# A change to a kernel

A Trainium2 kernel in raw Bass. Each change is traced through the code before it is run; then its result is given, and at the end why.

## The inputs

The reference program's inputs, by name, type and shape:

~~~text
x: float32 [4, 1024, 256]
ctx_1024: float32 [4, 77, 256]
mask_BxS_ff1: float32 [4, 1024]
mask_BxS2_ik0: int32 [4, 77]
L0_xattn_Ws: float32 [256, 256]
L0_xattn_W: float32 [256, 256]
L0_xattn_w: float32 [256, 1]
L0_xattn_b: float32 [1, 256]
L0_xattn_Wcw: float32 [1, 256]
L0_xattn_bcw: float32 [1]
L0_xattn_Wcb: float32 [1, 256]
L0_xattn_bcb: float32 [1]
L0_ffn_gate: float32 [256, 8]
L0_ffn_W1: float32 [8, 256, 1024]
L0_ffn_b1: float32 [8, 1024]
L0_ffn_W2: float32 [8, 1024, 256]
L0_ffn_b2: float32 [8, 256]
L0_ffn_Ws1: float32 [256, 1024]
L0_ffn_bs1: float32 [1024]
L0_ffn_Ws2: float32 [1024, 256]
L0_ffn_bs2: float32 [256]
~~~

## The kernel

This version passes the check below. Parts that the changes do not touch are left out, as marked.

~~~python
from contextlib import ExitStack
import concourse.bass as bass
from concourse import mybir
F32 = mybir.dt.float32
F32R = mybir.dt.float32r
BF16 = mybir.dt.bfloat16
I32 = mybir.dt.int32
U32 = mybir.dt.uint32
ALU = mybir.AluOpType
ACT = mybir.ActivationFunctionType
AX = mybir.AxisListType
P = 128
BANK = 512
EPS = 1e-5
NEG = 1e30
PAD = -3.0e38
CAP_FACTOR = 1.0
MIN_CAP = 8
RSQRT_MAGIC = 1597463007.0
FIRST_BIT = 29
BASE, TOP = 16512, 229344
EARLY_PAIR, LATE_SPLIT = 8, 8
FIRST_DIRECT = (4, 3, 3, 3, 2, 2, 2, 2)
AHEAD = 3
LAG = 2
LIST_FILL = (2, 3)
SPLIT_TERMS = ((1, 0), (0, 1), (0, 0))
ROUTE_PLACES = FIRST_BIT + 1 + 4
def tanh_blocks(B, UPB, C, T, G):
    rows = -(-T // G)
    blocks = []
    def block(units, k):
        pieces = [(r, G * k + r, c) for r in range(G) if G * k + r < T for c in range(C)]
        if len(units) == 1 or len(pieces) <= G:
            blocks.append((units, k, pieces))
        else:
            for c in range(C):
                blocks.append((units, k, [p for p in pieces if p[2] == c]))
# ... lines 39 to 53 left out
def direct_pieces(n, units, pieces):
    if n < len(FIRST_DIRECT):
        return FIRST_DIRECT[n]
    if len(units) > 1:
        return 1 if n % 3 == 0 and len(pieces) > 2 else 0
    return 1
def work_order(blocks, B, UPB, C, M, J, E, XB, NH):
    UNITS = B * UPB
    LAST = len(blocks)
    va, vb = UNITS - 2, UNITS - 1
    passes = len(SPLIT_TERMS) * C
    order, slots = [], {}
    starts = [min(n for n in range(LAST) if UPB * bb in blocks[n][0]) for bb in range(B)]
    ends_at = {v: max(n for n in range(LAST) if v in blocks[n][0]) for v in range(UNITS)}
    def at_slots(base, places, stages):
        for place, steps in zip(places, stages, strict=True):
            slots.setdefault(base + place, []).extend(steps)
    def pre(v):
        return [[("x_stats", v)], [("x_guess", v), ("x_newton", v)], [("x_norm", v)], [("x_turn", v, c) for c in range(C)],
                [("x_turned", v, c) for c in range(C)], *[[("project", v, co)] for co in range(C)],
                *[[("feat", v, co)] for co in range(C)]]
    def tail(v):
        return [[("rho_out", v)], [("rho_turn", v)], [("att_shift", v)], [("att_exp", v)], [("weigh", v, 0)],
                [("weigh", v, 1), ("gate_in", v)], [("gates", v)], [("y_guess", v), ("y_newton", v)],
                [("y_norm", v), ("store_xn2", v)], [("y_turn", v, c) for c in range(C)],
                *[[("y_turned", v, c)] for c in range(C)], [("whole", v)], [("logits", v)],
                [("logits_out", v), ("logits_turn", v)], [("logits_shift", v)]]
    def probs_of(v):
        return [[("logits_exp", v)], [("router", v)]]
    def down_ends(v):
        steps = [("down_end", v, half) for half in range(2)]
        steps.append(("store_out", v))
        if v + XB < UNITS:
            steps.append(("load_x", v + XB))
        return steps
# ... lines 89 to 106 left out
        before = starts[bb - 1]
# ... lines 108 to 119 left out
        begin, step = (starts[bb] + 15, 2.0) if bb + 1 < B else (starts[bb] + 14, 1.6)
# ... lines 121 to 126 left out
    def add(n):
        order.append(("add", n))
# ... lines 129 to 140 left out
    def fill(n=1):
        for _ in range(n):
            if filler:
                order.extend(filler.pop(0))
    def late_ffn(v):
        steps = []
        for m in range(M + 1):
            if m < M:
                steps.append([("up", v, m, 0, passes), ("gelu", v, m)])
            if m > 0:
                steps += [[("down", v, m - 1, 0, J // 2)], [("down", v, m - 1, J // 2, J)]]
        steps.append(down_ends(v))
        return steps
    filler += late_ffn(va) + late_ffn(vb)
    def split(ex):
        return [step for name in ("w1", "w2") for step in (("split_hi", name, ex), ("split_lo", name, ex))]
    end = tail(vb)
    end[7] = [("y_guess", vb), ("y_newton_last", vb)]
    order += [*end[0], *end[1], *end[2], ("att_exp", vb), ("logits_exp", va), *end[4], *end[5], *end[6], ("router", va), *end[7]]
# ... lines 160 to 165 left out
    order += [("exp_again",), *end[12], *end[14], *end[15], ("logits_exp", vb)]
    fill(1)
    order += [("router", vb)]
    order += [("values",), ("load_expert", 0), *split(0), ("load_expert", 1)]
    for hf in range(NH):
        order += [("probs_turn", hf), ("probs_out", hf)]
    for bit in range(FIRST_BIT, -1, -1):
# ... lines 173 to 185 left out
    for ex in range(2):
        order.append(("mark", ex))
        fill(LIST_FILL[ex])
        for q in range(4):
            order += [("mark_slots", ex, q), ("list", ex, q)]
        order += [("listed", ex), ("fold", ex), ("folded", ex), ("gather", ex)]
    order.append(("load_b2",))
    def turn_gathered(ex):
        return [step for c in range(C) for step in (("g_turn", ex, c), ("g_hi", ex, c), ("g_lo", ex, c))]
    def up(ex, m):
        return [("e_up", ex, m), ("e_gelu", ex, m), ("e_hi", ex, m), ("e_lo", ex, m)]
    fill(len(filler))
    order += turn_gathered(0)
    for m in range(LAG):
        order += up(0, m)
    order += split(1)
    for ex in range(E):
        for m in range(M):
            ahead = m + LAG
            if ahead < M:
                order += up(ex, ahead)
            elif ex + 1 < E:
                order += up(ex + 1, ahead - M)
            order.append(("e_down", ex, m))
            if m == 0 and ex + 2 < E:
                order += [("load_expert", ex + 2), ("mark", ex + 2)]
            if m < 4 and ex + 2 < E:
                order.append(("mark_slots", ex + 2, m))
            if m == 2 and ex + 1 < E:
                order += turn_gathered(ex + 1)
            if m == 4 and ex + 2 < E:
                order += [("list", ex + 2, q) for q in range(4)] + [("listed", ex + 2)]
            if m == 5 and ex + 2 < E:
                order += [("fold", ex + 2), ("folded", ex + 2), ("gather", ex + 2)]
        order += [("e_out", ex), ("scatter", ex)]
        if ex + 2 < E:
            order += split(ex + 2)
    return order
def xattn_moe_kernel(nc, x, ctx_rows, ctx_mask, Ws, W, w, b, Wcw, bcw, Wcb, bcb,
                     gate, W1, b1, W2, b2, Ws1, bs1, Ws2, bs2, out, xn2_dram):
    B, S, D = x.shape
    T = ctx_rows.shape[1]
    E, _, H = W1.shape
    C = D // P
    M = H // P
    TOK = BANK
    J = TOK // P
    UPB = S // TOK
    UNITS = B * UPB
    NTOK = B * S
    NT = NTOK // P
    CAP = max(MIN_CAP, int(CAP_FACTOR * NTOK / E))
    A = CAP // P
    G = 4
    I = -(-T // G)
    R = G * I
    ZB, XB, UR = 4, 6, 4
    WIDTH = UPB * TOK
    JT = P // E
    NH = NT // JT
    HC = 4
    NL = 3
    assert D % P == 0 and CAP == TOK and I <= 32 and NT % JT == 0 and NH == 2 and UNITS % 2 == 0 and P % E == 0
    with ExitStack() as ctx:
        cursor = [BASE]
        def sb(name, shape, dt=F32, at=None):
            n = 1
            for k in shape[1:]:
                n *= k
            where = cursor[0] if at is None else at
            if at is None:
                cursor[0] += -(-n * (2 if dt == BF16 else 4) // 32) * 32
            return nc.alloc_sbuf_tensor_at(name, shape, dt, offset=where)
# ... lines 259 to 267 left out
        ones = sb("ones", [P, P])
# ... lines 269 to 271 left out
        fold = sb("fold", [P, 32])
# ... lines 273 to 277 left out
        NV = M * E + M + 4 * C
# ... lines 279 to 287 left out
        scale = sb("scale", [P, 2, J])
# ... lines 289 to 305 left out
        score = sb("score", [P, NL, A])
# ... lines 307 to 324 left out
        x_at = cursor[0]
# ... lines 326 to 329 left out
        w1_s = [sb("w1_s0", [P, 2, C, H], F32R)]
        w2_s = [sb("w2_s0", [P, 2, M, D], F32R)]
        w1_raw = sb("w1_raw", [P, C, H])
        w2_raw = sb("w2_raw", [P, M, D])
        V = 5
# ... lines 335 to 343 left out
        hid = sb("hid", [P, HC, TOK])
        hid_s = sb("hid_s", [P, HC, 2, TOK], F32R)
        y = sb("y", [P, 2, A, D])
        assert cursor[0] <= early_end, (cursor[0], early_end)
        xg_s = sb("xg_s", [P, 2, 2, C, TOK], F32R, at=tr_at)
        w1_s.append(sb("w1_s1", [P, 2, C, H], F32R, at=ws1_at))
        w2_s.append(sb("w2_s1", [P, 2, M, D], F32R, at=ws1_at + 2 * C * H * 4))
        unit_bytes = J * D * 4
        assert ws1_at + 2 * (C * H + M * D) * 4 <= x_at + 2 * unit_bytes
        assert [v % XB for v in (UNITS - 2, UNITS - 1)] == [0, 1]
        xg = sb("xg", [P, 2, A, D], at=x_at + 2 * unit_bytes)
        b2_rep = sb("b2_rep", [P, E, D], at=x_at + 4 * unit_bytes)
        ctx_sb = setup[0:T, 0:B * D].rearrange("p (b d) -> p b d", b=B)
        txt_t = setup[:, B * D:B * D + C * B * T].rearrange("p (c n) -> p c n", c=C)
        wide = setup[:, 2048:2048 + 2 * C * P].rearrange("p (v c m) -> p v c m", v=2, c=C)
# ... lines 359 to 362 left out
        banks = [ctx.enter_context(nc.psum_tensor(f"bank{i}", [P, BANK], F32)) for i in range(8)]
        RHO, UP, DOWN, MISC = (0, 1), (2, 3), (4, 5), (6, 7)
        va, vb = UNITS - 2, UNITS - 1
        LIST, SLOTS = MISC
        TOTAL = RHO[0]
        tot_ps = banks[TOTAL]
        SUM = {0: (4, 5), 1: (0, 1)}
        out_rows = out.rearrange("b s d -> (b s) d")
        passes = len(SPLIT_TERMS) * C
        blocks = tanh_blocks(B, UPB, C, T, G)
        LAST = len(blocks)
        batch_end = [max(n for n in range(LAST) if blocks[n][0][0] // UPB == bb) for bb in range(B)]
        unit_end = [max(n for n in range(LAST) if v in blocks[n][0]) for v in range(UNITS)]
        order = work_order(blocks, B, UPB, C, M, J, E, XB, NH)
        EMPTIES = {
            "vec_out": lambda: UP[0], "txt_t": lambda c: DOWN[c], "txt_bias": lambda co: UP[co],
            "wide_out": lambda i: DOWN[i], "x_turned": lambda v, c: MISC[c], "feat": lambda v, co: MISC[co],
# ... lines 380 to 382 left out
            "left": lambda: TOTAL, "ranked": lambda name: TOTAL, "slots": lambda: MISC[0], "listed": lambda ex: LIST,
            "folded": lambda ex: SLOTS, "g_lo": lambda ex, c: MISC[c], "e_gelu": lambda ex, m: UP[m % 2],
        }
        BY_DMA = ("load_x", "load_expert", "load_b2", "store_xn2", "store_out", "gather", "scatter")
        count, at = {}, {}
        for step in order:
            kind, args = step[0], step[1:]
# ... lines 390 to 396 left out
        done_sem = {name: ctx.enter_context(nc.semaphore(name)) for name in count}
        final = {step[:3]: step for step in order if step[0] in ("up", "down")}
        def done(*step):
            name, n = at[step]
            return done_sem[name], n
        def signal(*step):
            return done_sem[at[step][0]]
        def semaphore(name):
            return ctx.enter_context(nc.semaphore(name))
        bank_empty = [done_sem[f"bank{i}_empty"] for i in range(8)]
        loaded = {name: semaphore(f"ld_{name}") for name in
# ... lines 408 to 410 left out
        xn2_stored = [semaphore(f"xn2_stored{v}") for v in range(UNITS)]
        stored = [semaphore(f"stored{v}") for v in range(UNITS)]
        gathered = [semaphore(f"gathered{k}") for k in range(2)]
        scattered = semaphore("scattered")
        consts = semaphore("consts")
        CONSTS = 11
        vector_link, pool_link = semaphore("vector_link"), semaphore("pool_link")
# ... lines 418 to 428 left out
        def x_rows(v):
            return x[v // UPB, (v % UPB) * TOK:(v % UPB + 1) * TOK, :].rearrange("(j p) d -> p j d", p=P)
        def bias_of(units, t, c):
            return txt_bias[:, c, units[0] // UPB * T + t:units[0] // UPB * T + t + 1]
        def feat_of(units, c):
            first = units[0] % UPB * TOK
            return feat[:, units[0] // UPB % 2, c, first:first + len(units) * TOK]
        block = ctx.enter_context(nc.Block())
        @block.sync
        def _(e):
            e.dma_start(x_ring[:, 0], x_rows(0)).then_inc(loaded["x0"], 16)
            e.dma_start(w_sb[:], W.rearrange("(c p) d -> p c d", p=P)).then_inc(loaded["w"], 16)
            e.dma_start(ctx_sb, ctx_rows.rearrange("b t d -> t b d")).then_inc(loaded["ctx"], 16)
            e.dma_start(ws_sb[:], Ws.rearrange("(c p) d -> p c d", p=P)).then_inc(loaded["ws"], 16)
            for name, src in vec_sources:
                e.dma_start(vec_rows[col[name]:col[name] + src.shape[0], :], src).then_inc(loaded[name], 16)
            e.dma_start(mask_i, ctx_mask.rearrange("b t -> (b t)").partition_broadcast(P)).then_inc(loaded["mask"], 16)
            e.dma_start(bc[:, 0:1], bcw.partition_broadcast(P)).then_inc(loaded["bcw"], 16)
            e.dma_start(bc[:, 1:2], bcb.partition_broadcast(P)).then_inc(loaded["bcb"], 16)
            e.dma_start(gate_sb[:], gate.rearrange("(c p) e -> p c e", p=P)).then_inc(loaded["gate"], 16)
            e.dma_start(bs2_rep[:], bs2.partition_broadcast(P)).then_inc(loaded["bs2"], 16)
            e.dma_start(x_ring[:, 1], x_rows(1)).then_inc(loaded["x1"], 16)
            e.dma_start(ws1_raw, Ws1.rearrange("(c p) h -> p c h", p=P)).then_inc(loaded["ws1"], 16)
            e.dma_start(ws2_sb[:], Ws2.rearrange("(m p) d -> p m d", p=P)).then_inc(loaded["ws2"], 16)
            for v in range(2, XB):
                e.dma_start(x_ring[:, v], x_rows(v)).then_inc(loaded[f"x{v}"], 16)
            for step in order:
                kind, args = step[0], step[1:]
                if kind == "store_xn2":
                    v, = args
                    e.wait_ge(*done("y_norm", v))
                    e.dma_start(xn2_dram[v * TOK:(v + 1) * TOK, :].rearrange("(j p) d -> p j d", p=P),
                                xn2[:, v % 2]).then_inc(xn2_stored[v], 16)
                elif kind == "store_out":
                    v, = args
                    rows = out[v // UPB, (v % UPB) * TOK:(v % UPB + 1) * TOK, :]
                    e.wait_ge(*done("down_end", v, 0))
                    e.wait_ge(*done("down_end", v, 1))
                    e.dma_start(rows.rearrange("(j p) d -> p j d", p=P), x_ring[:, v % XB]).then_inc(stored[v], 16)
                elif kind == "load_x":
                    v, = args
                    e.wait_ge(stored[v - XB], 16)
                    e.dma_start(x_ring[:, v % XB], x_rows(v)).then_inc(loaded[f"x{v}"], 16)
                elif kind == "load_expert":
                    ex, = args
                    if ex == 0:
                        e.wait_ge(*done("router", vb))
                        e.wait_ge(*done("tanh", LAST - 1))
                        e.wait_ge(*done("rho", LAST - 1))
                        e.wait_ge(*done("y_turned", vb, C - 1))
                        e.wait_ge(xn2_stored[vb], 16)
                    else:
                        e.wait_ge(*done("split_lo", "w1", ex - 1))
                    e.dma_start(w1_raw[:], W1[ex].rearrange("(c p) h -> p c h", p=P)).then_inc(loaded[f"w1_{ex}"], 16)
                    if ex > 0:
                        e.wait_ge(*done("split_lo", "w2", ex - 1))
                    e.dma_start(w2_raw[:], W2[ex].rearrange("(m p) d -> p m d", p=P)).then_inc(loaded[f"w2_{ex}"], 16)
                elif kind == "load_b2":
                    e.wait_ge(stored[4], 16)
                    e.wait_ge(stored[5], 16)
                    e.dma_start(b2_rep[:], b2.rearrange("e d -> (e d)").partition_broadcast(P)).then_inc(loaded["b2"], 16)
        @block.tensor
        def _(e):
            used = [0] * 8
            sums, begun = {}, set()
            left = {(v, r): sum(p[0] == r for units, _, pieces in blocks if v in units for p in pieces)
                    for v in range(UNITS) for r in range(G)}
            def take(bank):
                if used[bank]:
                    e.wait_ge(bank_empty[bank], used[bank])
                used[bank] += 1
                return banks[bank]
            def turn_four(dst, src, c):
                for j in range(J):
                    ins = e.transpose(dst[:, j * P:(j + 1) * P], src[:, j, c * P:(c + 1) * P], ident[:])
                return ins
            for step in order:
# ... lines 506 to 662 left out
                elif kind == "g_turn":
                    ex, c = args
                    e.wait_ge(gathered[ex % 2], 16 * A * (ex // 2 + 1))
                    turn_four(take(MISC[c]), xg[:, ex % 2], c).then_inc(signal(*step), 1)
                elif kind == "e_up":
                    ex, m = args
                    k = ex % 2
                    if m == 0:
                        e.wait_ge(*done("g_lo", ex, 0))
                        e.wait_ge(*done("g_lo", ex, C - 1))
                        e.wait_ge(*done("split_lo", "w1", ex))
                    dst = take(UP[m % 2])
                    for c in range(C):
                        for n, (i, j) in enumerate(SPLIT_TERMS):
                            ins = e.matmul(dst[:], w1_s[k][:, i, c, m * P:(m + 1) * P], xg_s[:, k, j, c, :],
                                           start=c == 0 and n == 0, stop=c == C - 1 and n == 2)
                    ins.then_inc(signal(*step), 1)
                elif kind == "e_down":
                    ex, m = args
                    k, h = ex % 2, m % HC
                    if m == 0:
                        e.wait_ge(*done("split_lo", "w2", ex))
                        sums = [take(bank) for bank in SUM[k]]
                    e.wait_ge(*done("e_lo", ex, m))
                    for a in range(A):
                        part = sums[a // 2][:, a % 2 * D:(a % 2 + 1) * D]
                        for n, (i, j) in enumerate(SPLIT_TERMS):
                            ins = e.matmul(part, hid_s[:, h, i, a * P:(a + 1) * P], w2_s[k][:, j, m, :],
                                           start=(m == 0 and n == 0 and a % 2 == 0), stop=(m == M - 1 and n == 2),
                                           skip_group_check=True)
                    ins.then_inc(signal(*step), 1)
        @block.scalar
        def _(e):
            for step in order:
# ... lines 697 to 740 left out
                    e.activation(u[:, m % UR], banks[UP[m % 2]][:], ACT.Gelu_apprx_tanh,
                                 bias=vec[:, col["bs1"] + m:col["bs1"] + m + 1]).then_inc(signal(*step), 1)
                elif kind == "split_hi":
                    name, ex = args
                    raw, parts = (w1_raw, w1_s[ex % 2]) if name == "w1" else (w2_raw, w2_s[ex % 2])
                    e.wait_ge(loaded[f"{name}_{ex}"], 16)
                    if ex == 1:
                        e.wait_ge(*done(*final["up", vb, M - 1]))
                        e.wait_ge(*done(*final["down", vb, M - 1]))
                        e.wait_ge(stored[va], 16)
                        e.wait_ge(stored[vb], 16)
                    elif ex > 1:
                        e.wait_ge(*done("e_down", ex - 2, M - 1))
                    e.activation(parts[:, 0], raw[:], ACT.Copy).then_inc(signal(*step), 1)
                elif kind == "g_hi":
                    ex, c = args
                    e.wait_ge(*done("g_turn", ex, c))
# ... lines 758 to 761 left out
                    else:
                        e.wait_ge(*done("e_up", ex - 2, M - 1))
                    e.activation(xg_s[:, ex % 2, 0, c, :], banks[MISC[c]][:], ACT.Copy).then_inc(signal(*step), 1)
                elif kind == "e_gelu":
                    ex, m = args
                    n, cb = ex * M + m, col["b1"] + ex * M + m
                    e.wait_ge(*done("e_up", ex, m))
                    if n >= HC:
                        e.wait_ge(*done("e_lo", (n - HC) // M, (n - HC) % M))
                    e.activation(hid[:, m % HC, :], banks[UP[m % 2]][:], ACT.Gelu_apprx_tanh,
                                 bias=vec[:, cb:cb + 1]).then_inc(signal(*step), 1)
                elif kind == "e_hi":
                    ex, m = args
                    n = ex * M + m
                    e.wait_ge(*done("e_gelu", ex, m))
                    if n >= HC:
                        e.wait_ge(*done("e_down", (n - HC) // M, (n - HC) % M))
                    e.activation(hid_s[:, m % HC, 0, :], hid[:, m % HC, :], ACT.Copy).then_inc(signal(*step), 1)
        @block.gpsimd
        def _(e):
            linked = 0
            def link(ins):
                nonlocal linked
                linked += 1
                ins.then_inc(pool_link, 1)
            e.memset(ident[:], 0.0).then_inc(consts, 1)
            e.wait_ge(consts, 1)
# ... lines 789 to 803 left out
            for step in order:
# ... lines 805 to 834 left out
                elif kind == "values":
# ... lines 836 to 844 left out
                    link(e.tensor_copy(vals[:, :, :, 2], probs[:]))
                    e.wait_ge(pool_link, linked)
                    link(e.tensor_tensor(rest[:], probs[:], vals[:, :, :, 2], ALU.subtract))
                    e.wait_ge(pool_link, linked)
                    link(e.tensor_copy(vals[:, :, :, 3], rest[:]))
                    e.wait_ge(pool_link, linked)
                    e.tensor_tensor(vals[:, :, :, 4], rest[:], vals[:, :, :, 3],
                                    ALU.subtract).then_inc(signal(*step), 1)
                elif kind == "split_lo":
                    name, ex = args
                    raw, parts = (w1_raw, w1_s[ex % 2]) if name == "w1" else (w2_raw, w2_s[ex % 2])
                    e.wait_ge(*done("split_hi", name, ex))
                    e.tensor_tensor(parts[:, 1], raw[:], parts[:, 0].bitcast(F32),
                                    ALU.subtract).then_inc(signal(*step), 1)
                elif kind == "gather":
                    ex, = args
                    e.wait_ge(*done("folded", ex))
                    if ex == 0:
                        e.wait_ge(stored[2], 16)
                        e.wait_ge(stored[3], 16)
                        for v in range(UNITS):
                            e.wait_ge(xn2_stored[v], 16)
                    elif ex > 1:
                        e.wait_ge(*done("g_turn", ex - 2, C - 1))
                    for a in range(A):
                        where = bass.IndirectOffsetOnAxis(idx[:, ex % NL, a:a + 1].bitcast(U32), 0)
                        e.indirect_dma_start(xg[:, ex % 2, a, :], None, xn2_dram[:, :], where).then_inc(gathered[ex % 2], 16)
                elif kind == "scatter":
                    ex, = args
                    if ex == 0:
                        for v in range(UNITS):
                            e.wait_ge(stored[v], 16)
                    else:
                        e.wait_ge(scattered, 16 * A * ex)
                    for a in range(A):
                        where = bass.IndirectOffsetOnAxis(idx[:, ex % NL, a:a + 1].bitcast(U32), 0)
                        e.wait_ge(done_sem["e_out"], A * ex + a + 1)
                        e.indirect_dma_start(out_rows, where, y[:, ex % 2, a, :], None,
                                             compute_op=ALU.add).then_inc(scattered, 16)
            e.wait_ge(scattered, 16 * A * E)
        @block.vector
        def _(e):
            linked = 0
            def link(ins):
                nonlocal linked
                linked += 1
                ins.then_inc(vector_link, 1)
            def normalise(src, dst, mean, factor):
                for j in range(J):
                    ins = e.tensor_scalar(dst[:, j, :], src[:, j, :], mean[:, j:j + 1], factor[:, j:j + 1], ALU.subtract, ALU.mult)
                return ins
            def rsqrt_guess(ry, ve):
                link(e.tensor_scalar(ry.bitcast(I32), ve.bitcast(I32), 1, None, ALU.logical_shift_right))
                e.wait_ge(vector_link, linked)
                return e.tensor_scalar(ry.bitcast(I32), ry.bitcast(I32), -1.0, RSQRT_MAGIC, ALU.mult, ALU.add)
            for step in order:
# ... lines 901 to 1277 left out
                elif kind == "g_lo":
# ... lines 1279 to 1281 left out
                    e.tensor_tensor(xg_s[:, ex % 2, 1, c, :], banks[MISC[c]][:], hi.bitcast(F32),
                                    ALU.subtract).then_inc(signal(*step), 1)
                elif kind == "e_lo":
                    ex, m = args
                    h = m % HC
                    e.wait_ge(*done("e_hi", ex, m))
                    e.tensor_tensor(hid_s[:, h, 1, :], hid[:, h, :], hid_s[:, h, 0, :].bitcast(F32),
                                    ALU.subtract).then_inc(signal(*step), 1)
                elif kind == "e_out":
                    ex, = args
                    k = ex % 2
                    e.wait_ge(*done("e_down", ex, M - 1))
                    if ex == 0:
                        e.wait_ge(loaded["b2"], 16)
                    elif ex > 1:
                        e.wait_ge(scattered, 16 * A * (ex - 1))
                    for a in range(A):
                        bank = SUM[k][a // 2]
                        ins = e.tensor_tensor(y[:, k, a, :], banks[bank][:, a % 2 * D:(a % 2 + 1) * D], b2_rep[:, ex, :], ALU.add)
                        if a % 2 == 1:
                            ins.then_inc(bank_empty[bank], 1)
                            e.wait_ge(bank_empty[bank], count[f"bank{bank}_empty"] + ex // 2 + 1)
                        else:
                            link(ins)
                            e.wait_ge(vector_link, linked)
                        e.tensor_scalar(y[:, k, a, :], y[:, k, a, :], score[:, ex % NL, a:a + 1], None,
                                        ALU.mult).then_inc(signal(*step), 1)
_INS = ['x', 'ctx_1024', 'mask_BxS2_ik0', 'L0_xattn_Ws', 'L0_xattn_W', 'L0_xattn_w', 'L0_xattn_b', 'L0_xattn_Wcw',
        'L0_xattn_bcw', 'L0_xattn_Wcb', 'L0_xattn_bcb', 'L0_ffn_gate', 'L0_ffn_W1', 'L0_ffn_b1', 'L0_ffn_W2',
        'L0_ffn_b2', 'L0_ffn_Ws1', 'L0_ffn_bs1', 'L0_ffn_Ws2', 'L0_ffn_bs2']
def kernel(**inputs):
# ... lines 1313 to 1317 left out
    arrays, args = {}, []
    for name in _INS:
        a = _np.ascontiguousarray(inputs[name])
        arrays[f"in_{name}_dram"] = a
        args.append(nc.dram_tensor(f"in_{name}_dram", a.shape, _mybir.dt.from_np(a.dtype), kind="ExternalInput").ap())
    shape = tuple(inputs['x'].shape)
    out = nc.dram_tensor("out_0_dram", shape, _mybir.dt.float32, kind="ExternalOutput").ap()
    xn2 = nc.dram_tensor("xn2_dram", (shape[0] * shape[1], shape[2]), _mybir.dt.float32, kind="Internal").ap()
# ... lines 1326 to 1329 left out
~~~

## The check

Each version is built for the chip and then run in the instruction-level simulator with its race detector on. The run must end, and the outputs must be finite and agree with the reference within bounds. A version can fail by a data race, a semaphore race, a deadlock, NaN or inf, wrong values, a read of memory that it has not written, or a refusal by the build. The simulator fills memory that was never written with NaN and refuses most reads of bytes that still belong to an earlier tile.

## Change 1, to the kernel above

~~~diff
--- before.py
+++ after.py
@@ -23,6 +23,7 @@
 FIRST_DIRECT = (4, 3, 3, 3, 2, 2, 2, 2)
 AHEAD = 3
 LAG = 2
+B2_ROWS = 33
 LIST_FILL = (2, 3)
 SPLIT_TERMS = ((1, 0), (0, 1), (0, 0))
 ROUTE_PLACES = FIRST_BIT + 1 + 4
@@ -57,7 +58,7 @@
     if len(units) > 1:
         return 1 if n % 3 == 0 and len(pieces) > 2 else 0
     return 1
-def work_order(blocks, B, UPB, C, M, J, E, XB, NH):
+def work_order(blocks, B, UPB, C, M, J, E, A, XB, NH):
     UNITS = B * UPB
     LAST = len(blocks)
     va, vb = UNITS - 2, UNITS - 1
@@ -152,8 +153,8 @@
         steps.append(down_ends(v))
         return steps
     filler += late_ffn(va) + late_ffn(vb)
-    def split(ex):
-        return [step for name in ("w1", "w2") for step in (("split_hi", name, ex), ("split_lo", name, ex))]
+    def split(name, ex, h):
+        return [("split_hi", name, ex, h), ("split_lo", name, ex, h)]
     end = tail(vb)
     end[7] = [("y_guess", vb), ("y_newton_last", vb)]
     order += [*end[0], *end[1], *end[2], ("att_exp", vb), ("logits_exp", va), *end[4], *end[5], *end[6], ("router", va), *end[7]]
@@ -166,7 +167,9 @@
     order += [("exp_again",), *end[12], *end[14], *end[15], ("logits_exp", vb)]
     fill(1)
     order += [("router", vb)]
-    order += [("values",), ("load_expert", 0), *split(0), ("load_expert", 1)]
+    order += [("values",), ("load_w1", 0), ("load_w2", 0)]
+    order += [step for name in ("w1", "w2") for h in range(2) for step in split(name, 0, h)]
+    order += [("load_w1", 1), ("load_w2", 1), ("b2_rows",), ("load_b2",), ("split_b2",)]
     for hf in range(NH):
         order += [("probs_turn", hf), ("probs_out", hf)]
     for bit in range(FIRST_BIT, -1, -1):
@@ -189,7 +192,6 @@
         for q in range(4):
             order += [("mark_slots", ex, q), ("list", ex, q)]
         order += [("listed", ex), ("fold", ex), ("folded", ex), ("gather", ex)]
-    order.append(("load_b2",))
     def turn_gathered(ex):
         return [step for c in range(C) for step in (("g_turn", ex, c), ("g_hi", ex, c), ("g_lo", ex, c))]
     def up(ex, m):
@@ -198,7 +200,6 @@
     order += turn_gathered(0)
     for m in range(LAG):
         order += up(0, m)
-    order += split(1)
     for ex in range(E):
         for m in range(M):
             ahead = m + LAG
@@ -206,20 +207,45 @@
                 order += up(ex, ahead)
             elif ex + 1 < E:
                 order += up(ex + 1, ahead - M)
-            order.append(("e_down", ex, m))
-            if m == 0 and ex + 2 < E:
-                order += [("load_expert", ex + 2), ("mark", ex + 2)]
-            if m < 4 and ex + 2 < E:
-                order.append(("mark_slots", ex + 2, m))
-            if m == 2 and ex + 1 < E:
-                order += turn_gathered(ex + 1)
-            if m == 4 and ex + 2 < E:
-                order += [("list", ex + 2, q) for q in range(4)] + [("listed", ex + 2)]
-            if m == 5 and ex + 2 < E:
-                order += [("fold", ex + 2), ("folded", ex + 2), ("gather", ex + 2)]
-        order += [("e_out", ex), ("scatter", ex)]
-        if ex + 2 < E:
-            order += split(ex + 2)
+            if m < M - 1:
+                order.append(("e_down", ex, m))
+            else:
+                for half in range(A // 2):
+                    order += [("e_sum", ex, half), ("e_out", ex, 2 * half), ("e_out", ex, 2 * half + 1)]
+                order.append(("scatter", ex))
+            after, next_but_one = ex + 1 < E, ex + 2 < E
+            if m == 0:
+                if after:
+                    order += split("w1", ex + 1, 0)
+                if next_but_one:
+                    order.append(("mark", ex + 2))
+            elif m == 1:
+                if after:
+                    order += split("w1", ex + 1, 1)
+                if next_but_one:
+                    order += [("load_w1", ex + 2), ("mark_slots", ex + 2, 0)]
+            elif m == 2:
+                if next_but_one:
+                    order.append(("mark_slots", ex + 2, 1))
+                if after:
+                    order += turn_gathered(ex + 1)
+            elif m == 3:
+                if next_but_one:
+                    order += [("mark_slots", ex + 2, 2), ("mark_slots", ex + 2, 3)]
+            elif m == 4:
+                if next_but_one:
+                    order += [("list", ex + 2, q) for q in range(4)]
+                if after:
+                    order += split("w2", ex + 1, 0)
+                if next_but_one:
+                    order.append(("listed", ex + 2))
+            elif m == 5:
+                if next_but_one:
+                    order.append(("fold", ex + 2))
+                if after:
+                    order += split("w2", ex + 1, 1)
+                if next_but_one:
+                    order += [("load_w2", ex + 2), ("folded", ex + 2), ("gather", ex + 2)]
     return order
 def xattn_moe_kernel(nc, x, ctx_rows, ctx_mask, Ws, W, w, b, Wcw, bcw, Wcb, bcb,
                      gate, W1, b1, W2, b2, Ws1, bs1, Ws2, bs2, out, xn2_dram):
@@ -344,6 +370,8 @@
         hid = sb("hid", [P, HC, TOK])
         hid_s = sb("hid_s", [P, HC, 2, TOK], F32R)
         y = sb("y", [P, 2, A, D])
+        b2_s = sb("b2_s", [B2_ROWS, E * D], F32R)
+        one_rows = sb("one_rows", [B2_ROWS, P], F32R)
         assert cursor[0] <= early_end, (cursor[0], early_end)
         xg_s = sb("xg_s", [P, 2, 2, C, TOK], F32R, at=tr_at)
         w1_s.append(sb("w1_s1", [P, 2, C, H], F32R, at=ws1_at))
@@ -352,7 +380,7 @@
         assert ws1_at + 2 * (C * H + M * D) * 4 <= x_at + 2 * unit_bytes
         assert [v % XB for v in (UNITS - 2, UNITS - 1)] == [0, 1]
         xg = sb("xg", [P, 2, A, D], at=x_at + 2 * unit_bytes)
-        b2_rep = sb("b2_rep", [P, E, D], at=x_at + 4 * unit_bytes)
+        b2_raw = sb("b2_raw", [B2_ROWS, E * D], at=x_at + 4 * unit_bytes)
         ctx_sb = setup[0:T, 0:B * D].rearrange("p (b d) -> p b d", b=B)
         txt_t = setup[:, B * D:B * D + C * B * T].rearrange("p (c n) -> p c n", c=C)
         wide = setup[:, 2048:2048 + 2 * C * P].rearrange("p (v c m) -> p v c m", v=2, c=C)
@@ -373,7 +401,7 @@
         LAST = len(blocks)
         batch_end = [max(n for n in range(LAST) if blocks[n][0][0] // UPB == bb) for bb in range(B)]
         unit_end = [max(n for n in range(LAST) if v in blocks[n][0]) for v in range(UNITS)]
-        order = work_order(blocks, B, UPB, C, M, J, E, XB, NH)
+        order = work_order(blocks, B, UPB, C, M, J, E, A, XB, NH)
         EMPTIES = {
             "vec_out": lambda: UP[0], "txt_t": lambda c: DOWN[c], "txt_bias": lambda co: UP[co],
             "wide_out": lambda i: DOWN[i], "x_turned": lambda v, c: MISC[c], "feat": lambda v, co: MISC[co],
@@ -383,7 +411,7 @@
             "left": lambda: TOTAL, "ranked": lambda name: TOTAL, "slots": lambda: MISC[0], "listed": lambda ex: LIST,
             "folded": lambda ex: SLOTS, "g_lo": lambda ex, c: MISC[c], "e_gelu": lambda ex, m: UP[m % 2],
         }
-        BY_DMA = ("load_x", "load_expert", "load_b2", "store_xn2", "store_out", "gather", "scatter")
+        BY_DMA = ("load_x", "load_w1", "load_w2", "load_b2", "store_xn2", "store_out", "gather", "scatter")
         count, at = {}, {}
         for step in order:
             kind, args = step[0], step[1:]
@@ -433,6 +461,12 @@
         def feat_of(units, c):
             first = units[0] % UPB * TOK
             return feat[:, units[0] // UPB % 2, c, first:first + len(units) * TOK]
+        def halves(name, ex, h):
+            raw, parts = (w1_raw, w1_s[ex % 2]) if name == "w1" else (w2_raw, w2_s[ex % 2])
+            n = raw.shape[1] // 2
+            return raw[:, h * n:(h + 1) * n], [parts[:, i, h * n:(h + 1) * n] for i in range(2)]
+        def down_of(ex, m):
+            return ("e_down", ex, m) if m < M - 1 else ("e_sum", ex, A // 2 - 1)
         block = ctx.enter_context(nc.Block())
         @block.sync
         def _(e):
@@ -469,7 +503,7 @@
                     v, = args
                     e.wait_ge(stored[v - XB], 16)
                     e.dma_start(x_ring[:, v % XB], x_rows(v)).then_inc(loaded[f"x{v}"], 16)
-                elif kind == "load_expert":
+                elif kind == "load_w1":
                     ex, = args
                     if ex == 0:
                         e.wait_ge(*done("router", vb))
@@ -478,15 +512,18 @@
                         e.wait_ge(*done("y_turned", vb, C - 1))
                         e.wait_ge(xn2_stored[vb], 16)
                     else:
-                        e.wait_ge(*done("split_lo", "w1", ex - 1))
+                        e.wait_ge(*done("split_lo", "w1", ex - 1, 1))
                     e.dma_start(w1_raw[:], W1[ex].rearrange("(c p) h -> p c h", p=P)).then_inc(loaded[f"w1_{ex}"], 16)
+                elif kind == "load_w2":
+                    ex, = args
                     if ex > 0:
-                        e.wait_ge(*done("split_lo", "w2", ex - 1))
+                        e.wait_ge(*done("split_lo", "w2", ex - 1, 1))
                     e.dma_start(w2_raw[:], W2[ex].rearrange("(m p) d -> p m d", p=P)).then_inc(loaded[f"w2_{ex}"], 16)
                 elif kind == "load_b2":
-                    e.wait_ge(stored[4], 16)
-                    e.wait_ge(stored[5], 16)
-                    e.dma_start(b2_rep[:], b2.rearrange("e d -> (e d)").partition_broadcast(P)).then_inc(loaded["b2"], 16)
+                    e.wait_ge(*done("b2_rows"))
+                    for row_of in (0, B2_ROWS - 1):
+                        e.dma_start(b2_raw[row_of:row_of + 1, :],
+                                    b2.rearrange("e d -> (e d)").unsqueeze(0)).then_inc(loaded["b2"], 16)
         @block.tensor
         def _(e):
             used = [0] * 8
@@ -670,26 +707,37 @@
                     if m == 0:
                         e.wait_ge(*done("g_lo", ex, 0))
                         e.wait_ge(*done("g_lo", ex, C - 1))
-                        e.wait_ge(*done("split_lo", "w1", ex))
+                        e.wait_ge(*done("split_lo", "w1", ex, 0))
+                        e.wait_ge(*done("split_lo", "w1", ex, 1))
                     dst = take(UP[m % 2])
                     for c in range(C):
                         for n, (i, j) in enumerate(SPLIT_TERMS):
                             ins = e.matmul(dst[:], w1_s[k][:, i, c, m * P:(m + 1) * P], xg_s[:, k, j, c, :],
                                            start=c == 0 and n == 0, stop=c == C - 1 and n == 2)
                     ins.then_inc(signal(*step), 1)
-                elif kind == "e_down":
-                    ex, m = args
+                elif kind in ("e_down", "e_sum"):
+                    ex, n = args
+                    m = n if kind == "e_down" else M - 1
                     k, h = ex % 2, m % HC
                     if m == 0:
-                        e.wait_ge(*done("split_lo", "w2", ex))
-                        sums = [take(bank) for bank in SUM[k]]
+                        e.wait_ge(*done("split_lo", "w2", ex, 0))
+                        e.wait_ge(*done("split_lo", "w2", ex, 1))
+                        if ex == 0:
+                            e.wait_ge(*done("split_b2"))
+                        if ex < 2:
+                            sums_of = [take(bank) for bank in SUM[k]]
+                        else:
+                            e.wait_ge(*done("e_out", ex - 2, A - 1))
+                            sums_of = [banks[bank] for bank in SUM[k]]
+                        for a in range(A):
+                            e.matmul(sums_of[a // 2][:, a % 2 * D:(a % 2 + 1) * D], one_rows[:], b2_s[:, ex * D:(ex + 1) * D],
+                                     start=a % 2 == 0, stop=False, skip_group_check=True)
                     e.wait_ge(*done("e_lo", ex, m))
-                    for a in range(A):
-                        part = sums[a // 2][:, a % 2 * D:(a % 2 + 1) * D]
-                        for n, (i, j) in enumerate(SPLIT_TERMS):
+                    for a in range(A) if kind == "e_down" else (2 * n, 2 * n + 1):
+                        part = sums_of[a // 2][:, a % 2 * D:(a % 2 + 1) * D]
+                        for term, (i, j) in enumerate(SPLIT_TERMS):
                             ins = e.matmul(part, hid_s[:, h, i, a * P:(a + 1) * P], w2_s[k][:, j, m, :],
-                                           start=(m == 0 and n == 0 and a % 2 == 0), stop=(m == M - 1 and n == 2),
-                                           skip_group_check=True)
+                                           start=False, stop=(m == M - 1 and term == 2), skip_group_check=True)
                     ins.then_inc(signal(*step), 1)
         @block.scalar
         def _(e):
@@ -741,17 +789,19 @@
                     e.activation(u[:, m % UR], banks[UP[m % 2]][:], ACT.Gelu_apprx_tanh,
                                  bias=vec[:, col["bs1"] + m:col["bs1"] + m + 1]).then_inc(signal(*step), 1)
                 elif kind == "split_hi":
-                    name, ex = args
-                    raw, parts = (w1_raw, w1_s[ex % 2]) if name == "w1" else (w2_raw, w2_s[ex % 2])
+                    name, ex, h = args
+                    raw, parts = halves(name, ex, h)
                     e.wait_ge(loaded[f"{name}_{ex}"], 16)
                     if ex == 1:
                         e.wait_ge(*done(*final["up", vb, M - 1]))
                         e.wait_ge(*done(*final["down", vb, M - 1]))
                         e.wait_ge(stored[va], 16)
                         e.wait_ge(stored[vb], 16)
+                    elif ex > 1 and name == "w1":
+                        e.wait_ge(*done("e_up", ex - 2, M - 1))
                     elif ex > 1:
-                        e.wait_ge(*done("e_down", ex - 2, M - 1))
-                    e.activation(parts[:, 0], raw[:], ACT.Copy).then_inc(signal(*step), 1)
+                        e.wait_ge(*done("e_sum", ex - 2, A // 2 - 1))
+                    e.activation(parts[0], raw, ACT.Copy).then_inc(signal(*step), 1)
                 elif kind == "g_hi":
                     ex, c = args
                     e.wait_ge(*done("g_turn", ex, c))
@@ -775,8 +825,17 @@
                     n = ex * M + m
                     e.wait_ge(*done("e_gelu", ex, m))
                     if n >= HC:
-                        e.wait_ge(*done("e_down", (n - HC) // M, (n - HC) % M))
+                        e.wait_ge(*done(*down_of((n - HC) // M, (n - HC) % M)))
                     e.activation(hid_s[:, m % HC, 0, :], hid[:, m % HC, :], ACT.Copy).then_inc(signal(*step), 1)
+                elif kind == "e_out":
+                    ex, a = args
+                    bank = banks[SUM[ex % 2][a // 2]]
+                    e.wait_ge(*done("e_sum", ex, a // 2))
+                    e.wait_ge(*done("folded", ex))
+                    if ex > 1:
+                        e.wait_ge(scattered, 16 * A * (ex - 1))
+                    e.activation(y[:, ex % 2, a, :], bank[:, a % 2 * D:(a % 2 + 1) * D], ACT.Identity,
+                                 scale=score[:, ex % NL, a:a + 1]).then_inc(signal(*step), 1)
         @block.gpsimd
         def _(e):
             linked = 0
@@ -850,16 +909,23 @@
                     e.wait_ge(pool_link, linked)
                     e.tensor_tensor(vals[:, :, :, 4], rest[:], vals[:, :, :, 3],
                                     ALU.subtract).then_inc(signal(*step), 1)
-                elif kind == "split_lo":
-                    name, ex = args
-                    raw, parts = (w1_raw, w1_s[ex % 2]) if name == "w1" else (w2_raw, w2_s[ex % 2])
-                    e.wait_ge(*done("split_hi", name, ex))
-                    e.tensor_tensor(parts[:, 1], raw[:], parts[:, 0].bitcast(F32),
+                elif kind == "b2_rows":
+                    e.wait_ge(stored[4], 16)
+                    e.wait_ge(stored[5], 16)
+                    e.memset(b2_raw[:], 0.0).then_inc(signal(*step), 1)
+                elif kind == "split_b2":
+                    last_row = slice(B2_ROWS - 1, B2_ROWS)
+                    e.tensor_copy(one_rows[:], ones[0:B2_ROWS, :])
+                    e.wait_ge(loaded["b2"], 32)
+                    link(e.tensor_copy(b2_s[:], b2_raw[:]))
+                    e.wait_ge(pool_link, linked)
+                    e.tensor_tensor(b2_s[last_row, :], b2_raw[last_row, :], b2_s[last_row, :].bitcast(F32),
                                     ALU.subtract).then_inc(signal(*step), 1)
                 elif kind == "gather":
                     ex, = args
                     e.wait_ge(*done("folded", ex))
                     if ex == 0:
+                        e.wait_ge(*done("split_b2"))
                         e.wait_ge(stored[2], 16)
                         e.wait_ge(stored[3], 16)
                         for v in range(UNITS):
@@ -878,7 +944,7 @@
                         e.wait_ge(scattered, 16 * A * ex)
                     for a in range(A):
                         where = bass.IndirectOffsetOnAxis(idx[:, ex % NL, a:a + 1].bitcast(U32), 0)
-                        e.wait_ge(done_sem["e_out"], A * ex + a + 1)
+                        e.wait_ge(*done("e_out", ex, a))
                         e.indirect_dma_start(out_rows, where, y[:, ex % 2, a, :], None,
                                              compute_op=ALU.add).then_inc(scattered, 16)
             e.wait_ge(scattered, 16 * A * E)
@@ -1287,25 +1353,11 @@
                     e.wait_ge(*done("e_hi", ex, m))
                     e.tensor_tensor(hid_s[:, h, 1, :], hid[:, h, :], hid_s[:, h, 0, :].bitcast(F32),
                                     ALU.subtract).then_inc(signal(*step), 1)
-                elif kind == "e_out":
-                    ex, = args
-                    k = ex % 2
-                    e.wait_ge(*done("e_down", ex, M - 1))
-                    if ex == 0:
-                        e.wait_ge(loaded["b2"], 16)
-                    elif ex > 1:
-                        e.wait_ge(scattered, 16 * A * (ex - 1))
-                    for a in range(A):
-                        bank = SUM[k][a // 2]
-                        ins = e.tensor_tensor(y[:, k, a, :], banks[bank][:, a % 2 * D:(a % 2 + 1) * D], b2_rep[:, ex, :], ALU.add)
-                        if a % 2 == 1:
-                            ins.then_inc(bank_empty[bank], 1)
-                            e.wait_ge(bank_empty[bank], count[f"bank{bank}_empty"] + ex // 2 + 1)
-                        else:
-                            link(ins)
-                            e.wait_ge(vector_link, linked)
-                        e.tensor_scalar(y[:, k, a, :], y[:, k, a, :], score[:, ex % NL, a:a + 1], None,
-                                        ALU.mult).then_inc(signal(*step), 1)
+                elif kind == "split_lo":
+                    name, ex, h = args
+                    raw, parts = halves(name, ex, h)
+                    e.wait_ge(*done("split_hi", name, ex, h))
+                    e.tensor_tensor(parts[1], raw, parts[0].bitcast(F32), ALU.subtract).then_inc(signal(*step), 1)
 _INS = ['x', 'ctx_1024', 'mask_BxS2_ik0', 'L0_xattn_Ws', 'L0_xattn_W', 'L0_xattn_w', 'L0_xattn_b', 'L0_xattn_Wcw',
         'L0_xattn_bcw', 'L0_xattn_Wcb', 'L0_xattn_bcb', 'L0_ffn_gate', 'L0_ffn_W1', 'L0_ffn_b1', 'L0_ffn_W2',
         'L0_ffn_b2', 'L0_ffn_Ws1', 'L0_ffn_bs1', 'L0_ffn_Ws2', 'L0_ffn_bs2']
~~~

### Trace

1. The diff, hunk by hunk.
 - `B2_ROWS = 33`; `work_order` gains `A`; `split` takes name, expert and half.
 - Early order: `load_w1/load_w2`, `split` halves of expert 0, then `b2_rows`, `load_b2`, `split_b2`. The old `load_b2` and `split(1)` places go.
 - Expert loop: last `e_down` becomes two `e_sum`, four `e_out`, then `scatter`; splits and loads are spread over m.
 - Buffers: `b2_s` [33, E*D] and `one_rows` [33, 128] after `y`; `b2_raw` replaces `b2_rep` over ring slots 4 and 5.
 - Helpers `halves`, `down_of`; `BY_DMA` renamed.
 - Sync: split load waits; b2 into rows 0 and 32, semaphore `b2` to 32.
 - PE: bias matmul opens banks 4,5 or 0,1; `e_sum` closes them.
 - Scalar: split halves, `e_hi` wait, `e_out`.
 - Pool: loses `split_lo`; gains `b2_rows`, `split_b2`; gather and scatter waits change.
 - Vector: loses `e_out`; gains `split_lo`.

2. Sizes. `SUM` holds A = 4 parts in two banks, so D = 256; C = 2. `[v % XB ...] == [0, 1]` and the ring's 6 slots fit UNITS = 8, E = 8. `b2_raw` takes E*D*4 = 8192 bytes, two `unit_bytes` of 4096: slots 4 and 5 exactly. `xg` ends at slot 4. Does `b2_raw` overwrite live data? `b2_rows` waits `stored[4]` and `stored[5]`; `load_x` refills only slots 0 and 1 for units 6 and 7. The slots are dead by then.

3. Space. `b2_s` adds 8192 bytes and `one_rows` 512. The bound `early_end` is set in lines left out, so the total cannot be formed; an assertion guards it. This remains a build risk.

4. Bias data. `memset(b2_raw)` zeroes 33 rows and signals; sync waits `b2_rows` and writes rows 0 and 32. Pool waits 32, the full count of both DMAs. The copy gives b2_s row 0 = rounded b2, rows 1..31 zero, row 32 = rounded b2; `wait_ge(pool_link, linked)`; then row 32 becomes raw minus rounded. With `one_rows` all ones, K = 33 sums high plus low: b2 on all 128 output partitions. Start partition 32 is a quadrant boundary. The operands of the matmul are both F32R and in SBUF.

5. Is `one_rows` finished when PE reads it? Its copy carries no increment; the signal is on the last Pool instruction. The Trainium skill's GPSIMD page says each core goes on only after its own share, and an instruction completes when all eight signal. The last instruction's completion therefore follows every core's share of the copy. Closed for PE, which waits `split_b2`.

6. Is the `one_rows` write itself early? It precedes `wait_ge(loaded["b2"], 32)`, and Pool no longer runs `split_lo`, which used to inherit load 0's waits on tanh, rho, `y_turned` and `xn2_stored[vb]`. `one_rows` lies in the region below `early_end`. Pool has run `values`, which reads `probs`; its first wait is not printed, but `probs` comes from `router(vb)`, whose data chain runs back through logits, `y_turned(vb)`, attention, rho and tanh. Only the DMA reading `xn2` is outside that chain. Whether `xn2` or anything else undrained sits under these last 512 bytes is in lines left out. `b2_s` is safe: sync issues `load_b2` after load 0's waits. A possible race stays open for `one_rows`.

7. PSUM opening, ex = 0. `take(4)`, `take(5)` wait for earlier empties. a=0 has start True and clears bank 4; a=1 start False finds clear bits and overwrites columns 256..511; a=2 clears bank 5; a=3 likewise. All later terms use start False and accumulate. The PSUM page's rule for groups sharing a bank is met. ex=1 takes banks 0,1 the same way. ex=2 waits `e_out(0, 3)`; Scalar is strict FIFO, so all four reads are done. No later `take` touches these banks after the filler is emptied, so the missing `bank_empty` increments are not missed.

8. PSUM closing. `e_sum(ex,0)` finishes a=0,1 in the first bank; Scalar reads that bank after `done("e_sum", ex, 0)` while PE writes the second. Banks differ, so no collision. M-1 occurs in no `e_down`; users of the last one now go through `down_of`, `e_sum` or, for the w1 split, `e_up(ex-2, M-1)`. `e_hi(ex+1,3)` waits `e_sum(ex,1)`, emitted earlier at the end of trip ex. No cycle.

9. `e_out` on Scalar: Identity of (sum + b2) times score, equal to the old add then multiply. PSUM input and SBUF output are legal. `score` was formerly read by its writer's engine; now `done("folded", ex)` is waited. That the score is written by then is in unseen lines. Overwrite: slot ex%3 is rewritten for ex+3 around trip ex+1, m=5; `e_lo(ex+1,2)` on Vector waits `e_hi`, which follows `e_out(ex)` in Scalar's FIFO. If the folding is on Vector, this closes. `y` reuse: wait of 16*A*(ex-1) means scatters 0..ex-2 landed. `scatter` waits each `done("e_out", ex, a)`, now one signal per a.

10. Vector lost the wait on `scattered`. Could `idx` reuse depend on it? The old wait at `e_out(ex)` covered scatters to ex-2 only, while folding for ex+3 needs scatter ex. It never gave that protection, so its removal takes nothing away there.

11. Split halves. w1_raw.shape[1] = 2 gives one c per half; w2 gives M/2 rows per half. First trip: `split("w1",1,0)` at m=0 has load 1 queued early, and its waits on final up/down and stored 6,7 follow the full filler. Middle: expert 3 during trip 2; w1 slot 1 was last read by `e_up(1, M-1)`, w2 slot 1 by `e_sum(1,1)`, both waited. `load_w1(4)` waits `split_lo("w1",3,1)`; Vector order covers half 0. Last trip: `after` is false, nothing emitted. PE waits both halves before `e_up` m=0 and `e_down` m=0; w1 is split by m=1 and used at M-2, w2 by m=5 and used next trip.

12. Early deadlock? Vector `split_lo(0)` waits Scalar, which waits load 0, which waits `router(vb)` and earlier steps. Pool waits stored 4,5, whose units are not in the `late_ffn` filler, then b2, behind load 1, which needs only the splits of expert 0. No edge returns.

13. Forecast. Dependencies, values and bank opening trace clean. The riskiest new access is the `one_rows` copy ahead of the b2 wait; the data chain through `router(vb)` orders it after nearly all early work, with the unseen layout and `early_end` as residue. A pass is expected; a race is the second possibility, a space refusal the third.

Verdict before the run: it passes the check (chance of passing: 75 in 100).

### Result

The version passed the check. It also gave the right result on a Trainium2 chip.

## Why change 1 passed

A near version failed with a data race:

~~~text
PsumBankConflict: PSUM bank conflict (core 0): Activation READ(bank4) and the earlier PE WRITE(bank4) both use PSUM bank 4, partitions 0-31, and nothing orders them: the earlier instruction is PE instruction #2527 and engine Activation is only synchronized with PE instructions through #2524.
Prior Instruction I-3450 :  PE Matmult out=[dt.float32@bank4_set+256:[[512, 128], [1, 256]]] in=[dt.float32r@w2_s0_115_set+1792:[[4096, 128], [1, 256]], dt.float32r@hid_s_128_set+3200:[[4096, 128], [1, 128]]] start_tensor_calc=False stop_tensor_calc=True tile_size=(128, 128) tile_position=(0, 0)  update:S[e_sum]++1
[cut]
~~~

From that version to this one (the hunks that bear on the fault; 2 others are left out):

~~~diff
--- before.py
+++ after.py
@@ -211,5 +211,6 @@
                 order.append(("e_down", ex, m))
             else:
-                order += [step for a in range(A) for step in (("e_sum", ex, a), ("e_out", ex, a))]
+                for half in range(A // 2):
+                    order += [("e_sum", ex, half), ("e_out", ex, 2 * half), ("e_out", ex, 2 * half + 1)]
                 order.append(("scatter", ex))
             after, next_but_one = ex + 1 < E, ex + 2 < E
@@ -733,9 +734,9 @@
                                      start=a % 2 == 0, stop=False, skip_group_check=True)
                     e.wait_ge(*done("e_lo", ex, m))
-                    for a in range(A) if kind == "e_down" else (n,):
+                    for a in range(A) if kind == "e_down" else (2 * n, 2 * n + 1):
                         part = sums_of[a // 2][:, a % 2 * D:(a % 2 + 1) * D]
-                        for n, (i, j) in enumerate(SPLIT_TERMS):
+                        for term, (i, j) in enumerate(SPLIT_TERMS):
                             ins = e.matmul(part, hid_s[:, h, i, a * P:(a + 1) * P], w2_s[k][:, j, m, :],
-                                           start=False, stop=(m == M - 1 and n == 2), skip_group_check=True)
+                                           start=False, stop=(m == M - 1 and term == 2), skip_group_check=True)
                     ins.then_inc(signal(*step), 1)
         @block.scalar
@@ -830,5 +831,5 @@
                     ex, a = args
                     bank = banks[SUM[ex % 2][a // 2]]
-                    e.wait_ge(*done("e_sum", ex, a))
+                    e.wait_ge(*done("e_sum", ex, a // 2))
                     e.wait_ge(*done("folded", ex))
                     if ex > 1:
~~~

The easiest break is reading a finished half of an accumulator bank while TensorE still adds to the other half. `part` puts a = 0 and a = 1 in bank 4 and a = 2 and a = 3 in bank 5 when k = 0. The version keeps each bank whole: `for a in range(A) if kind == "e_down" else (2 * n, 2 * n + 1)` completes both parts before the one `e_sum` increment, and `e_out` waits `done("e_sum", ex, a // 2)`. Scalar then reads bank 4 while TensorE writes only bank 5.

The near version signalled each a singly, with `(n,)` and `done("e_sum", ex, a)`. Its message shows the write at bank4+256, which is a = 1: hid_s+3200 is 3·1024 + 128 (h = 3, a = 1) and w2_s0+1792 is 7·256 (m = 7). Activation was synchronized through #2524, and #2527 is three matmuls later, one part's `SPLIT_TERMS`. The reading instruction is cut; it is likely `e_out` for a = 0, on columns 0 to 255.

The message gives the rule by bank and partitions. The Trainium skill's PSUM page agrees: disjoint columns of one bank and quadrant still collide. The kernel before the change read only after all four parts, through `done("e_down", ex, M - 1)`. The near version on a chip: not run.

The trace in hindsight. Step 8 decided it: both parts of a bank close before Scalar reads, and the next writes go to the other bank. Its sizes recount: D = 256, E = 8, `b2_raw` 8192 bytes, and the message's offsets confirm M = 8.

Steps 3 and 6 rested on left-out lines, for `early_end` and for what lies under `one_rows`; step 9 rested on them for who writes `score`, and step 12 for what `filler` already held. The result settles that the build finds the space, that the simulator sees no race on `one_rows` or `score`, and that no deadlock arises; the chip gave the right result in its run.

To carry over. When an accumulation's final step is split so that another engine can drain parts early, check that each completion signal covers every part sharing a PSUM bank and quadrant, since disjoint columns do not separate a TensorE write from a ScalarE read.
